# A change to a kernel

A Trainium2 kernel in Tile. Each change is traced through the code before it is run; then its result is given, and at the end why.

## The inputs

From the reference program:

~~~python
kernel_name = 'mk_gnn_resnorm_d1_gnn_r16_0762b3'
~~~

The reference program's inputs, by name, type and shape:

~~~text
x: float32 [512, 768]
src: int32 [16896]
dst: int32 [16896]
L0_gnn_W1: float32 [768, 6144]
L0_gnn_a_src1: float32 [8, 768]
L0_gnn_a_dst1: float32 [8, 768]
L0_gnn_b1: float32 [6144]
L0_gnn_W2: float32 [6144, 768]
L0_gnn_a_src2: float32 [1, 768]
L0_gnn_a_dst2: float32 [1, 768]
L0_gnn_b2: float32 [768]
~~~

## The kernel

This version passes the check below. Lines that stand in the diff are not repeated here, as marked.

~~~python
from contextlib import ExitStack
import concourse.bass as bass
import concourse.tile as tile
from concourse import mybir
from concourse._compat import with_exitstack
from concourse.masks import make_identity
F32 = mybir.dt.float32
F16 = mybir.dt.float16
BF16 = mybir.dt.bfloat16
I32 = mybir.dt.int32
AF = mybir.ActivationFunctionType
ALU = mybir.AluOpType
AX = mybir.AxisListType
NEG_SLOPE = 0.2
EPS_DEN = 1e-16
EPS_LN = 1e-5
NO_EDGE = -1e30
@with_exitstack
def kernel_body(
    ctx: ExitStack,
    tc: tile.TileContext,
    x: bass.AP,
    src: bass.AP,
    dst: bass.AP,
    w1: bass.AP,
    a_src1: bass.AP,
    a_dst1: bass.AP,
    b1: bass.AP,
    w2: bass.AP,
    a_src2: bass.AP,
    a_dst2: bass.AP,
    b2: bass.AP,
    out: bass.AP,
):
    nc = tc.nc
    P = 128
    N, D = x.shape
    H = a_src1.shape[0]
    E = src.shape[0]
    NT = N // P
    DC = D // P
    HALF = D // 2
    EC = E // P
    EH = EC // 2
    HK = DC // 2
    HN = N // 2
    L, R = slice(0, HALF), slice(HALF, D)
    assert N == NT * P and NT == 4 and D == DC * P and E == EC * P and EC == 2 * EH and EH <= P
    assert N <= 512 and HALF <= 512 and DC == 2 * HK
    const = ctx.enter_context(tc.tile_pool(name="const", bufs=1))
    keep = ctx.enter_context(tc.tile_pool(name="keep", bufs=1))
# ... lines 52 to 64 stand in the diff
        t_ = hpool.tile([P, NT, D], F32, name="hs")
        for t in range(NT):
            nc.sync.dma_start(t_[:, t, :], x[t * P:(t + 1) * P, :])
        return t_
    W1, W2, A = {}, {}, {}
    def load_w(W, h, slot, m):
        W[h] = []
        for r in range(2):
            w = wpool.tile([P, HK, D], F32, name=f"{slot}{r}")
            for k in range(r * HK, (r + 1) * HK):
                nc.sync.dma_start(w[:, k - r * HK, :], m[k * P:(k + 1) * P, :])
            W[h].append(w)
        t1 = wpool.tile([P, HK, HALF], F32, name=f"{slot}t1")
        upper = m[:HK * P, :].rearrange("(k p) d -> p k d", p=P)
        nc.sync.dma_start(t1, upper[:, :, L])
        nc.gpsimd.dma_start(t1, upper[:, :, R], accum_op=ALU.add)
        W[h].append(t1)
        def rest():
            nc.gpsimd.dma_start(W[h][0][:, :, R], m[HK * P:, R].rearrange("(k p) d -> p k d", p=P),
                                accum_op=ALU.add)
        return rest
    def load_w1(h, slot="w1"):
        return load_w(W1, h, slot, w1[:, h * D:(h + 1) * D])
    def load_w2(h, slot="w2"):
        return load_w(W2, h, slot, w2[h * D:(h + 1) * D, :])
# ... lines 90 to 96 stand in the diff
    W1[0] = [wpool.tile([P, HK, D], F32, name=f"w1{r}") for r in range(2)]
    for tiles, cols in (((2,), L), ((3,), R), ((0, 1), None)):
        for t in tiles:
            nc.scalar.dma_start(x_sb[:, t, :], x[t * P:(t + 1) * P, :])
        if cols is not None:
# ... lines 102 to 115 stand in the diff
    make_identity(nc, ident)
    eps_ln = const.tile([P, 1], F32, name="eps_ln")
    nc.vector.memset(eps_ln, EPS_LN)
    ones = const.tile([P, 1], F32, name="ones")
    nc.vector.memset(ones, 1.0)
    picks = const.tile([P, 2], F32, name="picks")
    for j in range(2):
        nc.vector.tensor_reduce(picks[:, j:j + 1], ident.rearrange("p (j k) -> p k j", k=32)[:, j, :], axis=AX.X,
# ... lines 124 to 132 stand in the diff
            nc.tensor.transpose(psi[:, (2 * j + r) * EH:(2 * j + r + 1) * EH], idx_f[:, j, r, :],
                                ident[:EH, :EH])
    nc.vector.tensor_copy(idx, psi[:, :2 * EC].rearrange("p (j c) -> p j c", j=2))
# ... lines 136 to 142 stand in the diff
            runs.append([c, c])
# ... lines 144 to 152 stand in the diff
                                   accum_out=stray)
    pst = tr.tile([P, 512], F32, name="tr")
    nc.tensor.matmul(pst[:1, :1], stray, ones, start=True, stop=True)
    flag = const.tile([1, 1], I32, name="flag")
    nc.vector.tensor_copy(flag, pst[:1, :1])
    cnt = keep.tile([P, NT, N], F32, name="cnt")
    absent = keep.tile([P, NT, N], BF16, name="absent")
    xT = keep.tile([P, DC, N], F32, name="xT")
    xS = keep.tile([P, 3, HK, HN], F32, name="xS")
    scr = keep.tile([P, D], BF16, name="scr")
    V = keep.tile([P, DC, 2], F32, name="V")
    al2 = keep.tile([P, 2, NT], F32, name="al2")
    own2 = keep.tile([P, NT], F32, name="own2")
    def left(aT, s):
        a11, a12 = aT[:, :HK, :HN], aT[:, HK:, :HN]
        a21, a22 = aT[:, :HK, HN:], aT[:, HK:, HN:]
        tt = nc.vector.tensor_tensor
        return dict(P1=a11, P2=a12, P3=s[:, 2], P4=a22, P5=s[:, 0], P6=s[:, 1], P7=a21), [
            lambda: tt(s[:, 0], a21, a22, op=ALU.subtract),
            lambda: tt(s[:, 1], s[:, 0], a11, op=ALU.subtract),
            lambda: tt(a21, a11, a21, op=ALU.subtract),
            lambda: tt(s[:, 2], a12, s[:, 1], op=ALU.add),
        ]
    def right(W_, slot):
        lo, hi, t1 = W_
        b11, t3, b21, b22 = lo[:, :, L], lo[:, :, R], hi[:, :, L], hi[:, :, R]
        t2, t4 = (wpool.tile([P, HK, HALF], F32, name=f"{slot}t{j}") for j in (2, 4))
        tt = nc.vector.tensor_tensor
        return dict(P1=b11, P2=b21, P3=b22, P4=t4, P5=t1, P6=t2, P7=t3), [
            lambda: tt(t2, t1, b22, op=ALU.add),
            lambda: tt(t4, t2, b21, op=ALU.add),
        ]
    def product(ps, A_, B_, p, i, start):
        for k in range(HK):
            nc.tensor.matmul(ps[:, :HALF], A_[p][:, k, i * P:(i + 1) * P], B_[p][:, k, :],
                             start=start and k == 0, stop=k == HK - 1, skip_group_check=True)
    HS, AL, BC = {}, {}, {}
    def new_alpha(h):
        AL[h] = (small.tile([P, NT], F32, name="al_s"), small.tile([P, NT], F32, name="al_d"))
    def logits(h, feats, t):
        for al, a, sign in zip(AL[h], A[h], (1.0, -1.0)):
            nc.vector.scalar_tensor_tensor(scr, feats[:, t, :], sign, a, op0=ALU.mult,
                                           op1=ALU.mult, accum_out=al[:, t:t + 1])
    def projection(h, XA, B_):
        HS[h] = hs = hpool.tile([P, NT, D], F32, name="hs")
        new_alpha(h)
        bank = {}
        tt = nc.vector.tensor_tensor
        def pair(p, i, start, empty):
            def multiply():
                if start:
                    bank[i] = mm.tile([P, 512], F32, name="mm")
                product(bank[i], XA, B_, p, i, start)
            return multiply, lambda: empty(i, bank[i][:, :HALF])
        steps = [
            ("P1", True, lambda i, ps: nc.scalar.copy(hs[:, 2 + i, L], ps)),
            ("P2", False, lambda i, ps: nc.scalar.copy(hs[:, i, L], ps)),
            ("P6", True, lambda i, ps: tt(hs[:, i, R], hs[:, 2 + i, L], ps, op=ALU.add)),
            ("P7", True, lambda i, ps: tt(hs[:, 2 + i, R], hs[:, i, R], ps, op=ALU.add)),
            ("P4", False, lambda i, ps: tt(hs[:, 2 + i, L], hs[:, i, R], ps, op=ALU.add)),
            ("P5", True, lambda i, ps: tt(hs[:, 2 + i, R], ps, hs[:, 2 + i, R], op=ALU.subtract)),
            ("P3", False, lambda i, ps: tt(hs[:, i, R], ps, hs[:, i, R], op=ALU.subtract)),
        ]
        return [pair(p, i, start, empty) for p, start, empty in steps for i in range(2)]
    def second(h, A_, B_):
        bank = {}
        def pair(p, i, start, acc, new):
            def multiply():
                if start:
                    bank[i] = mm.tile([P, 512], F32, name="mm")
                product(bank[i], A_, B_, p, i, start)
            def empty():
                a, ps = acc(i), bank[i][:, :HALF]
                if new and (h == 0 or h == H - 1 and p == "P1"):
                    nc.vector.tensor_scalar(a, ps, -1.0 if p == "P7" else 1.0, None, op0=ALU.mult)
                else:
                    nc.vector.tensor_tensor(a, a, ps, op=ALU.subtract if p == "P7" else ALU.add)
            return multiply, empty
        steps = [
            ("P1", True, lambda i: u2[:, i, :], True),
            ("P2", False, lambda i: h2[:, i, L], True),
            ("P6", True, lambda i: u2[:, i, :], False),
            ("P7", True, lambda i: h2[:, 2 + i, R], True),
            ("P4", False, lambda i: h2[:, 2 + i, L], True),
            ("P5", True, lambda i: h2[:, 2 + i, R], False),
# ... lines 238 to 243 stand in the diff
            for j, k in enumerate(ks):
                nc.tensor.transpose(ps[:, j * P:(j + 1) * P], x_sb[:, t, k * P:(k + 1) * P], ident)
            nc.scalar.copy(xT[:, ks.start:ks.stop, t * P:(t + 1) * P],
                           ps[:, :len(ks) * P].rearrange("p (k n) -> p k n", n=P))
    b1T = const.tile([P, H * DC], F32, name="b1T")
    nb1T = const.tile([P, H * DC], F32, name="nb1T")
    def counted(t, ps):
        nc.scalar.copy(cnt[:, t, :], ps[:, :N])
        nc.scalar.activation(absent[:, t, :], ps[:, :N], AF.Relu, bias=far, scale=NO_EDGE)
    def whole_projection(h):
        HS[h] = hs = hpool.tile([P, NT, D], F32, name="hs")
        new_alpha(h)
        bank = {}
        def step(t, cols, r):
            def multiply():
                if r == 0:
                    bank[t, cols.start] = mm.tile([P, 512], F32, name="mm")
                ps = bank[t, cols.start][:, :HALF]
                for k in range(HK):
                    nc.tensor.matmul(ps, xT[:, r * HK + k, t * P:(t + 1) * P], W1[h][r][:, k, cols],
                                     start=r == 0 and k == 0, stop=r == 1 and k == HK - 1)
                if r == 1:
                    nc.scalar.copy(hs[:, t, cols], ps)
# ... lines 267 to 273 stand in the diff
            nc.tensor.transpose(BC[h][:, t * P:(t + 1) * P],
                                AL[h][0][:, t:t + 1].to_broadcast([P, P]), ident)
    def lift(h, t):
        q = qpool.tile([P, N], F32, name="q")
# ... lines 278 to 380 stand in the diff
    def rank(q, t):
        nmax = small.tile([P, 1], F32, name="nmax")
        nc.vector.tensor_tensor_reduce(out=q, in0=q, in1=absent[:, t, :], scale=1.0, scalar=-NO_EDGE,
                                       op0=ALU.add, op1=ALU.min, accum_out=nmax)
        nc.scalar.activation(q, q, AF.Exp, bias=nmax, scale=-1.0)
        return q
    def weigh(q, t, scale=True):
        den = small.tile([P, 1], F32, name="den")
        nc.vector.scalar_tensor_tensor(q, q, 1.0, cnt[:, t, :], op0=ALU.mult, op1=ALU.mult,
                                       accum_out=den)
        rden = small.tile([P, 1], F32, name="rden")
        nc.vector.tensor_scalar(rden, den, EPS_DEN, None, op0=ALU.add)
        nc.vector.reciprocal(rden, rden)
        if scale:
            nc.vector.tensor_scalar(q, q, rden, None, op0=ALU.mult)
        return rden
    def turn(q, t):
        ps = tr.tile([P, 512], F32, name="tr")
# ... lines 399 to 416 stand in the diff
        pairs[n][0]()
        if n > 4:
            pairs[n - 1][1]()
# ... lines 420 to 459 stand in the diff
        spread(h + 1)
        pairs[2][0]()
        gsums[2]()
        pairs[3][0]()
        gsums[3]()
        pairs[2][1]()
        pairs[3][1]()
        q = []
        for n in range(2, 7):
            for m, _ in pairs[2 * n:2 * n + 2]:
                m()
            if n < 6:
                q.append(scores(h + 1, n - 2))
            if n > 2:
                weigh(q[n - 3], n - 3)
            for _, e in pairs[2 * n:2 * n + 2]:
                e()
        if h + 2 < H:
            load_w2(h + 1)()
        if h + 2 < H:
            B_, sums = right(W1[h + 2], "w1")
            pairs = projection(h + 2, XA, B_)
            B2, sums2 = right(W2[h + 1], "w2")
            for n in range(14):
# ... lines 484 to 493 stand in the diff
        else:
            for t in range(NT):
                turn(q[t], t)
# ... lines 497 to 508 stand in the diff
        finish.append(aggregate(H - 1, c))
# ... lines 510 to 516 stand in the diff
            sums2.pop(0)()
    rows = tr.tile([P, 512], F32, name="tr")
    nc.vector.memset(rows, 0.0)
    def add_rows(lhsT, rhs, j, cols, start, stop):
        nc.tensor.matmul(rows[32 * j:32 * j + 2, cols], lhsT, rhs, start=start, stop=stop,
                         tile_position=(0, 32 * j), skip_group_check=True)
    every = slice(0, N)
    pairs = second(H - 1, GA, B2)
    pairs[0][0]()
    for c in range(4):
        add_rows(V[:, c, :], gT[:, c, :], c, every, True, c == 3)
    pairs[1][0]()
    pairs[0][1]()
    finish.pop(0)()
    for c in (4, 5):
# ... lines 532 to 538 stand in the diff
    pairs[1][1]()
    pairs[2][0]()
    BC[H] = bc.tile([P, 512], F32, name="bc")
    nc.tensor.matmul(BC[H][:, :N], picks[:, 0:1].to_broadcast([P, P]), row2, start=True, stop=True)
    own = tr.tile([P, 512], F32, name="tr")
    for t in range(NT):
        nc.tensor.matmul(own[:, t:t + 1], row2[:, t * P:(t + 1) * P], picks[:, 1:2], start=True, stop=True)
    gsums[2]()
    pairs[3][0]()
    gsums[3]()
    nc.vector.tensor_copy(own2, own[:, :NT])
    AL[H] = (None, own2)
    pairs[2][1]()
    pairs[3][1]()
    q, rden = [], []
    for n in range(2, 7):
        for m, _ in pairs[2 * n:2 * n + 2]:
# ... lines 556 to 571 stand in the diff
        for g, cols in enumerate((L, R)):
            ps = mm.tile([P, 512], F32, name="mm")
            for s in (2, 3, 0, 1):
                nc.tensor.matmul(ps[:, :HALF], PT[:, s, t * P:(t + 1) * P], h2[:, s, cols],
                                 start=(s == 2), stop=(s == 1))
            if t == g == 0:
                turn(q[3], 3)
# ... lines 579 to 584 stand in the diff
        nc.scalar.activation(rstd, mv[:, 1:2], AF.Sqrt, bias=eps_ln)
        nc.vector.reciprocal(rstd, rstd)
        nc.vector.tensor_scalar(y[:, t, :], y[:, t, :], mv[:, 0:1], rstd, op0=ALU.subtract, op1=ALU.mult)
        nc.sync.dma_start(out[t * P:(t + 1) * P, :], y[:, t, :])
_INS = ['x', 'src', 'dst', 'L0_gnn_W1', 'L0_gnn_a_src1', 'L0_gnn_a_dst1', 'L0_gnn_b1',
        'L0_gnn_W2', 'L0_gnn_a_src2', 'L0_gnn_a_dst2', 'L0_gnn_b2']
_OUTS = [((512, 768), 'float32')]
def kernel(**inputs):
    import numpy as _np
    import concourse.bacc as _bacc
    import concourse.tile as _tile
    from concourse import mybir as _mybir
    from concourse.bass_utils import run_bass_kernel_spmd as _run
    nc = _bacc.Bacc("TRN2", target_bir_lowering=False, num_devices=1)
    arrays, args = {}, []
    for name in _INS:
        a = _np.ascontiguousarray(inputs[name])
        arrays[f"in_{name}_dram"] = a
        args.append(nc.dram_tensor(f"in_{name}_dram", a.shape, _mybir.dt.from_np(a.dtype), kind="ExternalInput").ap())
    for i, (shape, dtype) in enumerate(_OUTS):
        dt = _mybir.dt.from_np(_np.dtype(dtype))
        args.append(nc.dram_tensor(f"out_{i}_dram", shape, dt, kind="ExternalOutput").ap())
    with _tile.TileContext(nc) as tc:
        kernel_body(tc, *args)
    r = _run(nc, [arrays], core_ids=[0])
    got = tuple(r.results[0][f"out_{i}_dram"] for i in range(len(_OUTS)))
    return got[0]
~~~

## The check

Each version is built for the chip and then run in the instruction-level simulator with its race detector on. The run must end, and the outputs must be finite and agree with the reference within bounds. A version can fail by a data race, a semaphore race, a deadlock, NaN or inf, wrong values, a read of memory that it has not written, or a refusal by the build. The simulator fills memory that was never written with NaN and refuses most reads of bytes that still belong to an earlier tile. Tile gives a tile its slot at its first write; tiles of one tag take their slots in the order in which the code first writes them, while other ready work may be reordered; a deadlock over slots is found when the kernel is built.

## Change 1, to the kernel above

~~~diff
--- before.py
+++ after.py
@@ -52,13 +52,16 @@
     wpool = ctx.enter_context(tc.tile_pool(name="weights", bufs=1))
     hpool = ctx.enter_context(tc.tile_pool(name="hpool", bufs=2))
     small = ctx.enter_context(tc.tile_pool(name="small", bufs=4))
+    qpool = ctx.enter_context(tc.tile_pool(name="qpool", bufs=4))
+    counting = ExitStack()
+    ohp = counting.enter_context(tc.tile_pool(name="onehot", bufs=1))
     mm = ctx.enter_context(tc.tile_pool(name="mm", bufs=5, space=bass.MemoryType.PSUM))
     tr = ctx.enter_context(tc.tile_pool(name="tr", bufs=2, space=bass.MemoryType.PSUM))
     bc = ctx.enter_context(tc.tile_pool(name="bc", bufs=1, space=bass.MemoryType.PSUM))
     ctx.enter_context(tc.manual_schedule())
     def row_bcast(ap_row):
         return bass.AP(tensor=ap_row.tensor, offset=ap_row.offset, ap=[[0, P], [1, D]])
-    idx_i = const.tile([EH, 2, 2, P], I32, name="idx_i")
+    idx_i = ohp.tile([EH, 2, 2, P], I32, name="idx_i")
     for j, v in enumerate((dst, src)):
         nc.sync.dma_start(idx_i[:, j], v.rearrange("(r c p) -> c r p", p=P, c=EH))
     def load_x():
@@ -90,7 +93,7 @@
     def load_a(h, a_s, a_d):
         A[h] = []
         for name, a in (("a_s", a_s), ("a_d", a_d)):
-            v = wpool.tile([P, D], F32, name=name, bufs=2)
+            v = wpool.tile([P, D], F32, name=name)
             nc.sync.dma_start(v, row_bcast(a))
             A[h].append(v)
     x_sb = hpool.tile([P, NT, D], F32, name="hs")
@@ -102,14 +105,10 @@
             for r in range(2):
                 nc.sync.dma_start(W1[0][r][:, :, cols],
                                   w1[r * HK * P:(r + 1) * HK * P, cols].rearrange("(k p) d -> p k d", p=P))
-    b1_rows = const.tile([H * DC, P], F32, name="b1_rows")
+    b1_rows = ohp.tile([H * DC, P], F32, name="b1_rows")
     nc.sync.dma_start(b1_rows, b1.rearrange("(j p) -> j p", p=P))
-    load_w1(1, "w2")()
     load_a(0, a_src1[0], a_dst1[0])
-    load_a(1, a_src1[1], a_dst1[1])
-    b2_bc = const.tile([P, D], F32, name="b2_bc")
-    nc.sync.dma_start(b2_bc, row_bcast(b2))
-    nodes = const.tile([P, N], F16, name="nodes")
+    nodes = ohp.tile([P, N], F16, name="nodes")
     nc.gpsimd.iota(nodes, pattern=[[1, N]], base=0, channel_multiplier=0,
                    allow_small_or_imprecise_dtypes=True)
     ident = const.tile([P, P], F32, name="ident")
@@ -124,9 +123,9 @@
                                 op=ALU.add)
     far = const.tile([P, 1], F32, name="far")
     nc.vector.memset(far, -NO_EDGE)
-    idx_f = const.tile([EH, 2, 2, P], F32, name="idx_f")
+    idx_f = ohp.tile([EH, 2, 2, P], F32, name="idx_f")
     nc.vector.tensor_copy(idx_f, idx_i)
-    idx = const.tile([P, 2, EC], F32, name="idx")
+    idx = ohp.tile([P, 2, EC], F32, name="idx")
     psi = tr.tile([P, 512], F32, name="tr")
     for j in range(2):
         for r in range(2):
@@ -136,7 +135,7 @@
     B = 32
     W = 2 * B
     first = [min(max(round(((c + 0.5) * P * N / E) / B - 1), 0), N // B - 2) for c in range(EC)]
-    base = const.tile([P, EC], F32, name="base")
+    base = ohp.tile([P, EC], F32, name="base")
     runs = []
     for c in range(EC):
         if not runs or first[c] != first[runs[-1][0]]:
@@ -144,9 +143,9 @@
         runs[-1][1] = c + 1
     for lo, hi in runs:
         nc.gpsimd.memset(base[:, lo:hi], float(first[lo] * B))
-    rel = const.tile([P, EC], F16, name="rel")
+    rel = ohp.tile([P, EC], F16, name="rel")
     nc.vector.tensor_tensor(rel, idx[:, 0, :], base, op=ALU.subtract)
-    below = const.tile([P, EC], F16, name="below")
+    below = ohp.tile([P, EC], F16, name="below")
     nc.vector.tensor_scalar(below, rel, 0.0, None, op0=ALU.is_lt)
     stray = const.tile([P, 1], F32, name="stray")
     nc.vector.scalar_tensor_tensor(below, rel, float(W), below, op0=ALU.is_ge, op1=ALU.add,
@@ -238,6 +237,7 @@
             ("P3", False, lambda i: h2[:, i, R], True),
         ]
         return [pair(p, i, *rest) for p, *rest in steps for i in range(2)]
+    load_w1(1, "w2")()
     def turn_x(t):
         for ks in (range(4), range(4, DC)):
             ps = mm.tile([P, 512], F32, name="mm")
@@ -267,7 +267,6 @@
             return multiply
         groups = ((2, L), (3, L), (2, R), (3, R), (0, L), (0, R), (1, L), (1, R))
         return [step(t, cols, r) for t, cols in groups for r in range(2)]
-    qpool = ctx.enter_context(tc.tile_pool(name="qpool", bufs=4))
     def spread(h):
         BC[h] = bc.tile([P, 512], F32, name="bc")
         for t in range(NT):
@@ -278,103 +277,104 @@
         nc.scalar.activation(q, BC[h][:, :N], AF.Identity, bias=AL[h][1][:, t:t + 1], scale=-1.0)
         nc.vector.scalar_tensor_tensor(q, q, NEG_SLOPE, q, op0=ALU.mult, op1=ALU.min)
         return q
-    with tc.tile_pool(name="onehot", bufs=4) as ohp:
-        order = []
-        for g in range(NT):
-            rs = [list(range(lo, hi)) for lo, hi in runs if lo * NT // EC == g]
-            while any(rs):
-                order.append([r.pop(0) for r in rs if r])
-        hits = {}
-        for c in range(EC):
-            for k in range(2):
-                hits[first[c] + k] = hits.get(first[c] + k, 0) + 1
-        todo = dict(hits)
-        cps, done = {}, 0
-        od = ohp.tile([P, EC, W], BF16, name="odw", bufs=1)
-        def destinations(lo, hi):
-            hi = min(hi, EC)
-            nc.vector.tensor_tensor(od[:, lo:hi, :],
-                                    rel[:, lo:hi].unsqueeze(2).to_broadcast([P, hi - lo, W]),
-                                    nodes[:, :W].unsqueeze(1).to_broadcast([P, hi - lo, W]),
-                                    op=ALU.is_equal)
-        def sources(wave):
-            hot = {}
+    order = []
+    for g in range(NT):
+        rs = [list(range(lo, hi)) for lo, hi in runs if lo * NT // EC == g]
+        while any(rs):
+            order.append([r.pop(0) for r in rs if r])
+    hits = {}
+    for c in range(EC):
+        for k in range(2):
+            hits[first[c] + k] = hits.get(first[c] + k, 0) + 1
+    todo = dict(hits)
+    cps, done = {}, 0
+    od = ohp.tile([P, EC, W], BF16, name="odw", bufs=1)
+    def destinations(lo, hi):
+        hi = min(hi, EC)
+        nc.vector.tensor_tensor(od[:, lo:hi, :],
+                                rel[:, lo:hi].unsqueeze(2).to_broadcast([P, hi - lo, W]),
+                                nodes[:, :W].unsqueeze(1).to_broadcast([P, hi - lo, W]),
+                                op=ALU.is_equal)
+    def sources(wave):
+        hot = {}
+        for c in wave:
+            hot[c] = ohp.tile([P, N], BF16, name="os", bufs=28)
+            nc.vector.tensor_scalar(hot[c], nodes, idx[:, 1, c:c + 1], None, op0=ALU.is_equal)
+        return hot
+    def count(wave, hot):
+        nonlocal done
+        for k in range(2):
             for c in wave:
-                hot[c] = ohp.tile([P, N], BF16, name="os", bufs=28)
-                nc.vector.tensor_scalar(hot[c], nodes, idx[:, 1, c:c + 1], None, op0=ALU.is_equal)
-            return hot
-        def count(wave, hot):
-            nonlocal done
-            for k in range(2):
-                for c in wave:
-                    b = first[c] + k
-                    t, r = b * B // P, b * B % P
-                    if t not in cps:
-                        cps[t] = tr.tile([P, 512], F32, name="tr")
-                    nc.tensor.matmul(cps[t][r:r + B, :N], od[:, c, k * B:(k + 1) * B], hot[c],
-                                     start=todo[b] == hits[b], stop=todo[b] == 1,
-                                     tile_position=(0, r), skip_group_check=True)
-                    todo[b] -= 1
-            while done < NT and all(todo[b] == 0 for b in range(done * P // B, (done + 1) * P // B)):
-                counted(done, cps[done])
-                done += 1
-        XA, xsums = left(xT, xS)
-        B1, tsums = right(W1[1], "w2")
-        items = whole_projection(0)
-        turns = {0: 2, 2: 3, 6: 0, 10: 1}
-        wholes = len(items)
-        extra = {2: xsums[:1], 3: tsums[:1], 4: [*tsums[1:], lambda: logits(0, HS[0], 2)],
-                 5: [xsums[1], lambda: logits(0, HS[0], 3)], 6: [*xsums[2:], lambda: logits(0, HS[0], 0)],
-                 7: [lambda: logits(0, HS[0], 1)]}
-        BW = 4
-        batches = [order[i:i + BW] for i in range(0, len(order), BW)]
-        pos, ready, quarter = 0, 0, EC // NT
-        for n, batch in enumerate(batches):
-            while ready <= max(c for wave in batch for c in wave):
-                destinations(ready, ready + quarter)
-                ready += quarter
-            hot = [sources(wave) for wave in batch]
-            for f in extra.pop(n, []):
-                f()
-            want = min(2 + ((n + 1) * (wholes + 4) * BW + len(order) - 1) // len(order), wholes + 4)
-            while pos < want:
-                if pos == wholes:
-                    pairs = projection(1, XA, B1)
-                    items += [lambda p=p: (p[0](), p[1]()) for p in pairs[:4]]
-                if pos in turns:
-                    turn_x(turns[pos])
-                items[pos]()
-                pos += 1
-            if n == 2:
-                psb = mm.tile([P, 512], F32, name="mm")
-                nc.tensor.transpose(psb[:, :H * DC], b1_rows, ident[:H * DC, :H * DC])
-                nc.scalar.copy(b1T, psb[:, :H * DC])
-                nc.scalar.activation(nb1T, psb[:, :H * DC], AF.Copy, scale=-1.0)
-            if n + 1 == len(batches):
-                spread(0)
-                q = [lift(0, t) for t in range(NT)]
-            if n == 1:
-                again = nc.values_load(flag[:1, :1], min_val=0, max_val=E)
-            for wave, h_ in zip(batch, hot):
-                count(wave, h_)
-        assert not extra and pos == len(items) and done == NT
-        with tc.If(again != 0):
-            for t in range(NT):
-                ps = mm.tile([P, 512], F32, name="mm")
-                for c in range(EC):
-                    o1 = ohp.tile([P, P], BF16, name="od")
-                    o2 = ohp.tile([P, N], BF16, name="os", bufs=28)
-                    nc.vector.tensor_scalar(o1, nodes[:, t * P:(t + 1) * P], idx[:, 0, c:c + 1], None,
-                                            op0=ALU.is_equal)
-                    nc.vector.tensor_scalar(o2, nodes, idx[:, 1, c:c + 1], None, op0=ALU.is_equal)
-                    nc.tensor.matmul(ps[:, :N], o1, o2, start=c == 0, stop=c == EC - 1)
-                counted(t, ps)
+                b = first[c] + k
+                t, r = b * B // P, b * B % P
+                if t not in cps:
+                    cps[t] = tr.tile([P, 512], F32, name="tr")
+                nc.tensor.matmul(cps[t][r:r + B, :N], od[:, c, k * B:(k + 1) * B], hot[c],
+                                 start=todo[b] == hits[b], stop=todo[b] == 1,
+                                 tile_position=(0, r), skip_group_check=True)
+                todo[b] -= 1
+        while done < NT and all(todo[b] == 0 for b in range(done * P // B, (done + 1) * P // B)):
+            counted(done, cps[done])
+            done += 1
+    XA, xsums = left(xT, xS)
+    B1, tsums = right(W1[1], "w2")
+    items = whole_projection(0)
+    turns = {0: 2, 2: 3, 6: 0, 10: 1}
+    wholes = len(items)
+    extra = {2: xsums[:1], 3: tsums[:1], 4: [*tsums[1:], lambda: logits(0, HS[0], 2)],
+             5: [xsums[1], lambda: logits(0, HS[0], 3)], 6: [*xsums[2:], lambda: logits(0, HS[0], 0)],
+             7: [lambda: logits(0, HS[0], 1)]}
+    BW = 4
+    batches = [order[i:i + BW] for i in range(0, len(order), BW)]
+    pos, ready, quarter = 0, 0, EC // NT
+    for n, batch in enumerate(batches):
+        while ready <= max(c for wave in batch for c in wave):
+            destinations(ready, ready + quarter)
+            ready += quarter
+        hot = [sources(wave) for wave in batch]
+        for f in extra.pop(n, []):
+            f()
+        want = min(2 + ((n + 1) * (wholes + 4) * BW + len(order) - 1) // len(order), wholes + 4)
+        while pos < want:
+            if pos == wholes:
+                pairs = projection(1, XA, B1)
+                items += [lambda p=p: (p[0](), p[1]()) for p in pairs[:4]]
+            if pos in turns:
+                turn_x(turns[pos])
+            items[pos]()
+            pos += 1
+        if n == 2:
+            psb = mm.tile([P, 512], F32, name="mm")
+            nc.tensor.transpose(psb[:, :H * DC], b1_rows, ident[:H * DC, :H * DC])
+            nc.scalar.copy(b1T, psb[:, :H * DC])
+            nc.scalar.activation(nb1T, psb[:, :H * DC], AF.Copy, scale=-1.0)
+        if n + 1 == len(batches):
+            spread(0)
+            q = [lift(0, t) for t in range(NT)]
+        if n == 1:
+            again = nc.values_load(flag[:1, :1], min_val=0, max_val=E)
+        for wave, h_ in zip(batch, hot):
+            count(wave, h_)
+    assert not extra and pos == len(items) and done == NT
+    with tc.If(again != 0):
+        for t in range(NT):
+            ps = mm.tile([P, 512], F32, name="mm")
+            for c in range(EC):
+                o1 = ohp.tile([P, P], BF16, name="od", bufs=4)
+                o2 = ohp.tile([P, N], BF16, name="os", bufs=28)
+                nc.vector.tensor_scalar(o1, nodes[:, t * P:(t + 1) * P], idx[:, 0, c:c + 1], None,
+                                        op0=ALU.is_equal)
+                nc.vector.tensor_scalar(o2, nodes, idx[:, 1, c:c + 1], None, op0=ALU.is_equal)
+                nc.tensor.matmul(ps[:, :N], o1, o2, start=c == 0, stop=c == EC - 1)
+            counted(t, ps)
+    counting.close()
     late = ctx.enter_context(tc.tile_pool(name="late", bufs=1))
     h2 = late.tile([P, NT, D], F32, name="h2")
     u2 = late.tile([P, 2, HALF], F32, name="u2")
     gT = late.tile([P, DC, N], F32, name="gT")
     gS = late.tile([P, 3, HK, HN], F32, name="gS")
     PT = late.tile([P, NT, N], F32, name="PT")
+    pS = late.tile([P, 3, 2, HN], F32, name="pS")
     work = ctx.enter_context(tc.tile_pool(name="work", bufs=2))
     def scores(h, t):
         return rank(lift(h, t), t)
@@ -399,18 +399,87 @@
         for s in range(NT):
             nc.tensor.transpose(ps[:, s * P:(s + 1) * P], q[:, s * P:(s + 1) * P], ident)
         nc.scalar.copy(PT[:, :, t * P:(t + 1) * P], ps[:, :N].rearrange("p (s d) -> p s d", d=P))
+    def elu(h, c, z, cols, name, spare=None):
+        j = h * DC + c
+        n = z.shape[-1]
+        neg = work.tile([P, n], F32, name=f"n{name}")
+        pos = work.tile([P, n], F32, name=f"z{name}", bufs=3 if name == "r" else 2) if spare is None else spare
+        nc.scalar.activation(neg, z, AF.Relu, bias=nb1T[:, j:j + 1], scale=-1.0)
+        nc.scalar.activation(pos, z, AF.Relu, bias=b1T[:, j:j + 1])
+        nc.scalar.activation(neg, neg, AF.Exp, scale=-1.0)
+        return lambda: nc.vector.scalar_tensor_tensor(gT[:, c, cols], neg, -1.0, pos, op0=ALU.add, op1=ALU.add)
     def aggregate(h, c):
         ps = mm.tile([P, 512], F32, name="mm")
         for s in range(NT):
             nc.tensor.matmul(ps[:, :N], HS[h][:, s, c * P:(c + 1) * P], PT[:, s, :],
                              start=(s == 0), stop=(s == NT - 1))
-        j = h * DC + c
-        neg = work.tile([P, N], F32, name="neg")
-        pos = work.tile([P, N], F32, name="pos")
-        nc.scalar.activation(neg, ps[:, :N], AF.Relu, bias=nb1T[:, j:j + 1], scale=-1.0)
-        nc.scalar.activation(pos, ps[:, :N], AF.Relu, bias=b1T[:, j:j + 1])
-        nc.scalar.activation(neg, neg, AF.Exp, scale=-1.0)
-        return lambda: nc.vector.scalar_tensor_tensor(gT[:, c, :], neg, -1.0, pos, op0=ALU.add, op1=ALU.add)
+        return elu(h, c, ps[:, :N], slice(0, N), "r")
+    near, far_ = slice(0, HN), slice(HN, N)
+    def left_sums(h):
+        hs = HS[h]
+        a11, a12, a21, a22 = hs[:, :2, L], hs[:, 2:, L], hs[:, :2, R], hs[:, 2:, R]
+        s1, s2, s4 = (gS.rearrange("p a k n -> p a (k n)")[:, j, :].rearrange("p (k n) -> p k n", k=2)
+                      for j in range(3))
+        tt = nc.vector.tensor_tensor
+        return dict(P1=a11, P2=a12, P3=s4, P4=a22, P5=s1, P6=s2, P7=a21), [
+            lambda: tt(s1, a21, a22, op=ALU.subtract),
+            lambda: tt(s2, s1, a11, op=ALU.subtract),
+            lambda: tt(a21, a11, a21, op=ALU.subtract),
+            lambda: tt(s4, a12, s2, op=ALU.add),
+        ]
+    def right_sums():
+        b11, b12, b21, b22 = PT[:, :2, near], PT[:, :2, far_], PT[:, 2:, near], PT[:, 2:, far_]
+        t1, t2, t4 = pS[:, 0], pS[:, 1], pS[:, 2]
+        tt = nc.vector.tensor_tensor
+        return dict(P1=b11, P2=b21, P3=b22, P4=t4, P5=t1, P6=t2, P7=b12), [
+            lambda: tt(t1, b11, b12, op=ALU.add),
+            lambda: tt(t2, t1, b22, op=ALU.add),
+            lambda: tt(b12, b12, b22, op=ALU.add),
+            lambda: tt(t4, t2, b21, op=ALU.add),
+        ]
+    def mixed(h, A_, B_, between):
+        tt = nc.vector.tensor_tensor
+        bank, u, w, zr = {}, {}, {}, {}
+        finish = []
+        def part(c, j, p, start):
+            ps = bank[c][j // 2][:, j % 2 * HN:(j % 2 + 1) * HN]
+            for k in range(2):
+                nc.tensor.matmul(ps, A_[p][:, k, c * P:(c + 1) * P], B_[p][:, k, :], start=start and k == 0,
+                                 stop=k == 1, skip_group_check=True)
+            return ps
+        def first(c):
+            bank[c] = [mm.tile([P, 512], F32, name="mm") for _ in range(2)]
+            p1 = part(c, 0, "P1", True)
+            u[c] = work.tile([P, HN], F32, name="u")
+            nc.scalar.copy(u[c], p1)
+            p6, p7, p5 = part(c, 1, "P6", True), part(c, 2, "P7", True), part(c, 3, "P5", True)
+            w[c] = work.tile([P, HN], F32, name="w")
+            zr[c] = work.tile([P, N], F32, name="zr", bufs=3)
+            tt(u[c], u[c], p6, op=ALU.add)
+            tt(w[c], u[c], p7, op=ALU.add)
+            tt(zr[c][:, far_], p5, w[c], op=ALU.subtract)
+        def then(c):
+            p2, p4, p3 = part(c, 0, "P2", False), part(c, 2, "P4", False), part(c, 3, "P3", False)
+            now = [elu(h, c, p2, near, "l")]
+            tt(zr[c][:, near], w[c], p4, op=ALU.add)
+            tt(u[c], p3, u[c], op=ALU.subtract)
+            now.append(elu(h, HK + c, zr[c], slice(0, N), "r", spare=zr[c]))
+            now.append(elu(h, c, u[c], far_, "l", spare=u[c]))
+            return now
+        first(0)
+        first(1)
+        between[0]()
+        finish = then(0)
+        first(2)
+        for f in finish:
+            f()
+        between[1]()
+        finish = then(1)
+        last_ = then(2)
+        for f in finish:
+            f()
+        return last_
+    load_a(1, a_src1[1], a_dst1[1])
     for t in range(NT):
         rank(q[t], t)
     for n in range(4, 14):
@@ -420,40 +489,53 @@
         if n in (5, 7, 8, 9):
             t = (5, 7, 8, 9).index(n)
             weigh(q[t], t)
+        if n == 7:
+            AA, sums = left_sums(0)
+            for f in sums[:2]:
+                f()
         if 8 <= n < 12:
             turn(q[n - 8], n - 8)
+        if n == 10:
+            for f in sums[2:]:
+                f()
         if n > 11:
             logits(1, HS[1], n - 10)
     pairs[13][1]()
+    BB, sums = right_sums()
+    for f in sums:
+        f()
     load_w2(0)()
     B2, pending = right(W2[0], "w2")
     for h in range(H - 1):
         if h + 2 < H:
             load_w1(h + 2)()
-            load_a(h + 2, a_src1[h + 2], a_dst1[h + 2])
         else:
             last_sum = load_w2(H - 1, "w1")
-            load_a(H, a_src2[0], a_dst2[0])
+            A[H] = []
+            for j, a in ((2, a_src2[0]), (4, a_dst2[0])):
+                v = wpool.tile([P, HK, HALF], F32, name=f"w1t{j}").rearrange("p k n -> p (k n)")[:, :D]
+                nc.sync.dma_start(v, row_bcast(a))
+                A[H].append(v)
         GA, gsums = left(gT, gS)
-        finish = []
-        for c in range(DC):
-            finish.append(aggregate(h, c))
-            if c:
-                finish.pop(0)()
-            if c in (0, 2 if h + 2 < H else 1):
-                logits(h + 1, HS[h + 1], c // 2 if h + 2 < H else c)
-            if h + 2 == H and c > 1:
-                for k in ((0, 1), (2,), (3,), (4, 5))[c - 2]:
+        def rows(t):
+            logits(h + 1, HS[h + 1], t)
+            for f in pending:
+                f()
+            pending.clear()
+            if h + 2 == H:
+                for k in range(t * HK, (t + 1) * HK):
                     for v, a, sign in zip(range(2), A[H], (1.0, -1.0)):
                         nc.vector.scalar_tensor_tensor(scr, W2[H - 1][k // HK][:, k % HK, :], sign, a, op0=ALU.mult,
                                                        op1=ALU.mult, accum_out=V[:, k, v:v + 1])
-            if c > 1 and pending:
-                pending.pop(0)()
+        finish = mixed(h, AA, BB, [lambda: rows(0), lambda: rows(1)])
+        if h + 2 < H:
+            load_a(h + 2, a_src1[h + 2], a_dst1[h + 2])
         pairs = second(h, GA, B2)
         for m, _ in pairs[:2]:
             m()
         pairs[0][1]()
-        finish.pop(0)()
+        for f in finish:
+            f()
         gsums[0]()
         gsums[1]()
         pairs[1][1]()
@@ -484,10 +566,18 @@
                 pairs[n][0]()
                 if n < 2:
                     sums[n]()
+                if n == 1:
+                    AA, sums3 = left_sums(h + 1)
                 pairs[n][1]()
-                if n in (1, 3, 5, 7):
-                    turn(q[n // 2], n // 2)
-                if n in (8, 10):
+                if n < 4:
+                    turn(q[n], n)
+                if 1 <= n < 5:
+                    sums3.pop(0)()
+                if n == 5:
+                    BB, sums3 = right_sums()
+                if 5 <= n < 9:
+                    sums3.pop(0)()
+                if n in (9, 10):
                     sums2.pop(0)()
                 if n in (11, 13):
                     logits(h + 2, HS[h + 2], 2 + (n - 11) // 2)
@@ -497,12 +587,14 @@
             last_sum()
             B2, sums2 = right(W2[H - 1], "w1")
     xr = load_x()
+    b2_bc = wpool.tile([P, HK, D], F32, name="w20")[:, 0, :]
+    nc.sync.dma_start(b2_bc, row_bcast(b2))
     AL[H] = (al2[:, 0, :], al2[:, 1, :])
     GA, gsums = left(gT, gS)
     finish = []
     parts = [(h2[:, 2 + i, L], i, ALU.add) for i in range(2)] + [
         (h2[:, j + i, R], i, ALU.subtract) for j in (2, 0) for i in range(2)]
-    def fold():
+    def fold(parts):
         for part, i, op in parts:
             nc.vector.tensor_tensor(part, part, u2[:, i, :], op=op)
     for c in range(DC):
@@ -510,7 +602,7 @@
         if c:
             finish.pop(0)()
         if c == 0:
-            fold()
+            fold(parts)
         elif c < 5:
             logits(H, h2, c - 1)
         if c in (2, 4):
@@ -532,7 +624,7 @@
         add_rows(V[:, c, :], gT[:, c, :], c - 4, every, False, True)
     for t in range(NT):
         add_rows(al2[:, :, t], ident, 2, slice(t * P, (t + 1) * P), False, t == NT - 1)
-    row2 = work.tile([P, N], F32, name="neg")
+    row2 = work.tile([P, N], F32, name="nr")
     nc.scalar.copy(row2, rows[:, :N])
     gsums[0]()
     gsums[1]()
@@ -556,16 +648,20 @@
             m()
         if n < 6:
             q.append(scores(H, n - 2))
+        empty = [e for _, e in pairs[2 * n:2 * n + 2]]
+        empty[0]()
         if n > 2:
             rden.append(weigh(q[n - 3], n - 3, scale=False))
-        for _, e in pairs[2 * n:2 * n + 2]:
-            e()
-        if n == 2:
-            fold()
+        empty[1]()
+        if n == 3:
+            fold(parts[:2])
+        elif n == 4:
+            fold(parts[2:])
         if n > 3:
             turn(q[n - 4], n - 4)
-    for t in range(NT):
-        nc.gpsimd.tensor_tensor(xr[:, t, :], xr[:, t, :], b2_bc, op=ALU.add)
+    def bias(t):
+        nc.vector.tensor_tensor(xr[:, t, :], xr[:, t, :], b2_bc, op=ALU.add)
+    bias(0)
     y = hpool.tile([P, NT, D], F32, name="hs")
     for t in range(NT):
         st = small.tile([P, 2, nc.vector.BN_STATS_DIM], F32, name="st")
@@ -579,6 +675,8 @@
             nc.vector.scalar_tensor_tensor(y[:, t, cols], ps[:, :HALF], rden[t], xr[:, t, cols],
                                            op0=ALU.mult, op1=ALU.add)
             nc.vector.bn_stats(st[:, g, :], y[:, t, cols])
+            if g == 0 and t + 1 < NT:
+                bias(t + 1)
         mv = small.tile([P, nc.vector.BN_AGGR_DIM], F32, name="mv")
         nc.vector.bn_aggr(mv, st)
         rstd = small.tile([P, 1], F32, name="rstd")
~~~

### Trace

1. Hunks in order.
 - `qpool` moves up. `ohp` opens early under `counting`, and the index tiles move into it.
 - `a_s`/`a_d` drop to one slot. `load_w1(1, "w2")`, `load_a(1)` and the `b2_bc` load move later.
 - The counting loop is dedented, and `counting.close()` precedes `late`, which gains `pS`.
 - `aggregate` is split into `elu` plus matmuls. New are `left_sums`, `right_sums` and `mixed`, with tags `u`, `w`, `zr`, `nl`, `zl`, `nr` and two `mm` banks per chunk.
 - The head loop calls `mixed`; `A[H]` moves into tags `w1t2`, `w1t4`; `b2_bc` moves into `w20`.
 - `fold` takes its parts; the bias add moves from GpSimd to VectorE.

2. The pool moves. `ohp` is the last SBUF pool opened before the PSUM pools and is closed before `late`. Does anything read its tiles after that? `idx`, `nodes` and `od` are last read inside `with tc.If(again != 0)`. `b1_rows` is read at `n == 2`, and what survives is `b1T` and `nb1T`, in `const`. Nothing reads them after `counting.close()`.

3. One slot for `a_s`. `load_a(0)` is read by `logits(0, …)` in extras 4 to 7. `load_a(1, …)` stands after the whole loop. `logits(1)` runs for t = 2, 3 at n = 12, 13 and for t = 0, 1 in `rows`. The next `load_a(h + 2)` comes after `mixed`, which has called both. Every reader precedes the next writer in code.

4. `A[H]` in `w1t2`/`w1t4`. Each slot is 3·384 = 1152 floats and 768 are used; the DMA writes exactly the `[:, :D]` view that is read. The earlier tenants, the sums from `right(W1[H-1], "w1")`, finished with their projection one trip before.
 The later tenant is `right(W2[H - 1], "w1")`, whose first sum writes the new `w1t2` tile at c = 2, while `logits(H, h2, c - 1)` still reads `A[H][0]` at c = 3 and 4. Is that a cycle? The new tile waits for those logits, but the logits need only `h2`, `A[H]` and `scr`, none of which depends on the new `t2`. They are ready work that may be reordered ahead of the waiting sum, and the order of first writes within the tag is kept. It would be a cycle only if VectorE were held to code order. That is a doubt, with no data cycle behind it.

5. `b2_bc` in `w20`. The earlier tenant `W2[H-2][0]` is used by `second(H-2)`, whose pairs are all issued inside the last trip. `W2[H-1]` sits in the `w1` slots. Only row 0 is written and only row 0 is read. `bias(0)` comes before `y`, and `bias(t+1)` is issued at g = 0 of trip t, before trip t+1 reads `xr[:, t+1]`. Both operands are SBUF tiles starting at partition 0, so the Trainium skill's VectorE warning about two inputs in different quadrants does not apply.

6. Sums. `left_sums` views `gS` as [P,3,768], each slice becoming [P,2,384], matching `hs[:, :2, L]`. Its sum 3 rewrites `a21`, after sum 1 has read it. `right_sums` uses `PT` halves [P,2,256]; t1 reads `b12` before the third lambda replaces it. `pS` is [P,3,2,256]. Shapes agree, and `gS` is reused by `gsums` only after `mixed`.

7. Slots in `mixed`. `first(0)` and `first(1)` take four of five `mm` banks. `then(0)` empties both of chunk 0's banks before `first(2)` needs two. `zr` has three slots for three chunks; `u` and `w` have two, and chunk 0's are finished by the deferred `for f in finish` placed after `first(2)`. For `first(2)`, u[2] waits for the `elu` lambda reading `u[0]`, which is coded after `first(2)`. That lambda needs only ScalarE results of `then(0)`, so again it is ready work and there is no data cycle.

8. What the products must yield. From `projection`: P1 start, then P2 without start into the same bank gives P1+P2. U2 = P1+P6. U3 = U2+P7. P4 without start onto P7 gives U2+(P7+P4). P5 start gives P5−U3, then P3 on top gives (P5+P3)−U2. There P1 and P6 never share a live bank, because `if start` takes a new tile.

9. Bits in `mixed`, chunk c = 0. `part` places j in `bank[c][j // 2]`, columns `j % 2 * HN`. So j = 0, 1 share bank A (columns 0–255 and 256–511, 2 KiB exactly), and j = 2, 3 share bank B. Issue order on TensorE:
 - P1, j=0, start: clears all of A, then writes and sets columns 0–255; k=1 accumulates.
 - P6, j=1, start=True: clears all of A again, including columns 0–255, then sets 256–511.
 - P7, j=2, start: clears B and sets 0–255.
 - P5, j=3, start: clears B and sets 256–511.
 - P2, j=0, no start: k=0 finds clear bits and overwrites P1; k=1 adds. Columns 0–255 hold P2 alone.
 - P4, j=2, no start: bits clear, so it overwrites P7 and holds P4 alone.
 - P3, j=3, no start: bits set, so it holds P5+P3.
 The Trainium skill's PSUM page states this: `first_mm` clears the bits of the whole 2 KiB bank over the written quadrants, and a later matmul without it overwrites there, with no error. `skip_group_check=True` silences the group check.

10. Do the consumers expect that? `tt(zr[c][:, near], w[c], p4, op=ALU.add)` has w = U3, so it needs P4 alone, and that holds. `tt(u[c], p3, u[c], …)` needs P5+P3, and that holds. `now = [elu(h, c, p2, near, "l")]` needs P1+P2 but gets P2 alone. P1 survives only in `u[c]`, which has become P1+P6 and is not added here. If instead a start cleared only its own columns, P2 would be right but `w + p4` would count P7 twice. Under either reading one quadrant is wrong.

11. Size. The lost P1 is `a11·b11`: sources in tiles 0–1 aggregated into destinations 0–255, for channels c = 0..2, in every trip `for h in range(H - 1)`. About half of each such aggregate is gone before the ELU. The values stay finite, since they are partial sums, and flow through `gT` into `second` and the output.

12. Elsewhere. The reads of `p1`, `p6`, `p7` and `p5` are ordered before later writes by Tile's same-bank tracking. `elu` outputs cover `gT[:, c]` near and far, and `gT[:, HK + c]` over `slice(0, N)`, so all six chunks are written. In `elu`, `spare=zr[c]` is read as `z` by the `neg` activation before `pos` overwrites it.

13. Weighing. The forecast is finite wrong values: P6's start flag clears P1's bits in the shared bank, so P2 replaces P1 instead of adding, on every schedule. The slot inversion of step 4 would be met earlier, at the build, but only if VectorE kept strict code order; it ranks below the certain fault.

Verdict before the run: it gives wrong values (chance of passing: 4 in 100).

### Result

The version deadlocked.

~~~text
DeadlockException: Deadlock detected!
Tile a_s_3844 (needed by I-3845, InstDMACopy from kernel.py::97) is waiting for a slot of tag 'a_s' (without tag= or offset=, a tile's tag is its name) of pool 'weights' (bufs=1); all of that tag's slots are held by a_s_3570.
Tile u_3781 (needed by I-3782, InstTensorCopy from kernel.py::454) is waiting for a slot of tag 'u' (without tag= or offset=, a tile's tag is its name) of pool 'work' (bufs=2); all of that tag's slots are held by u_3722, u_3739.
If the tiles on a line above must be live at the same time, raise bufs= for their tag or give some of them another tag.
  line 705, in kernel: with _tile.TileContext(nc) as tc:
~~~

## Trying a fix

`u_3781` is `u[2]` at the `nc.scalar.copy` in `first(2)`; `u_3722` and `u_3739` are `u[0]` and `u[1]`. The last reader of `u[0]` is a `finish` lambda coded after `first(2)`. Under `manual_schedule`, VectorE stops first at the sum on `u[2]`, which awaits that copy. `a_s_3844` only follows: `a_s_3570` awaits `rows(1)`. Step 7 dismissed this order. Running `finish` first closes it without space.

Likewise `then(2)` takes `nl` before `then(1)` is finished, and `w1t2` is written at c=2 before the logits at c=3, 4. Two faults are hidden: P6's start (step 9), and `second`'s P1 reading `gT[:, 2, near]` before the returned lambdas write it.

~~~diff
--- before.py
+++ after.py
@@ -453,5 +453,5 @@
             u[c] = work.tile([P, HN], F32, name="u")
             nc.scalar.copy(u[c], p1)
-            p6, p7, p5 = part(c, 1, "P6", True), part(c, 2, "P7", True), part(c, 3, "P5", True)
+            p6, p7, p5 = part(c, 1, "P6", False), part(c, 2, "P7", True), part(c, 3, "P5", True)
             w[c] = work.tile([P, HN], F32, name="w")
             zr[c] = work.tile([P, N], F32, name="zr", bufs=3)
@@ -471,13 +471,12 @@
         between[0]()
         finish = then(0)
-        first(2)
         for f in finish:
             f()
+        first(2)
         between[1]()
         finish = then(1)
-        last_ = then(2)
         for f in finish:
             f()
-        return last_
+        return then(2)
     load_a(1, a_src1[1], a_dst1[1])
     for t in range(NT):
@@ -532,9 +531,9 @@
             load_a(h + 2, a_src1[h + 2], a_dst1[h + 2])
         pairs = second(h, GA, B2)
+        for f in finish:
+            f()
         for m, _ in pairs[:2]:
             m()
         pairs[0][1]()
-        for f in finish:
-            f()
         gsums[0]()
         gsums[1]()
@@ -606,5 +605,5 @@
         elif c < 5:
             logits(H, h2, c - 1)
-        if c in (2, 4):
+        if c in (4, 5):
             sums2.pop(0)()
     rows = tr.tile([P, 512], F32, name="tr")
~~~

Each slot's last reader now precedes its next writer in code, so VectorE meets no inversion. P1's start has cleared its whole bank, so P6 without start overwrites its own columns and leaves P1's bits for P2; P5's start still lets P4 overwrite P7. `gT` is complete before `second`. No tile grows. A further fault in the left-out lines, or a limit on space, is the remaining risk; a pass is likelier than not. Chance of passing: 77 in 100.

The patched version passed the check.

The run confirms that the patched version builds and gives right values in the simulator; it was not run on a chip. No run tested a hunk alone, so the hunks for P6, `w1t2` and `gT` are not proven singly. The patch cures the deadlock: on VectorE the lambdas of `finish` now stand before the sums of `first(2)`. "Likewise `then(2)` takes `nl`" overstates: VectorE's work in `then(2)` needs no `nl` tile, so moving `then(2)` behind the second `finish` adds unneeded order.

## Why change 1 failed

The rule comes from the code and the message: under `ctx.enter_context(tc.manual_schedule())` each engine evidently keeps code order, so a slot wait is fatal when every slot of the tag is held by a tile whose last reader stands, on its engine, behind work that needs the waiting tile. Before the change, `aggregate` filled two slots each of `neg` and `pos` on ScalarE, and `finish.pop(0)()` ran the older lambda before the next chunk took a third.

On a chip. The build stops while the instructions are being ordered, so no program exists and nothing reaches a chip.

The trace in hindsight. Step 7 met this exact place and closed it with "so again it is ready work", assuming that VectorE would be reordered. It also counted `w` with `u`, but the last reader of w[0], `tt(zr[c][:, near], w[c], p4, op=ALU.add)`, stands in `then(0)`, ahead of `first(2)`, so `w` has no part in the cycle. The first hunk's context prints `ctx.enter_context(tc.manual_schedule())`, which the trace never weighed.

Step 4 rests on the same assumption: in code order its `w1t2` wait is a second cycle (not run alone). The patched version moves those sums to c = 4 and 5, after the last logits.

Steps 8 to 10 stand by the PSUM page (not run alone); the patched version drops P6's start. Step 11's "The values stay finite", which step 13 repeats, fails by the code: in the first trip P1 of `second` is coded before the lambda that first writes `gT[:, 2, near]`, so it would read a part of `gT` that is not yet written. Step 12 checked that all six chunks are written, not when. Step 13 ranked a run-time fault above a build-time one, which is met first. In step 2, the tile held in the variable `od` is last read in `count`, before the `tc.If`; that step's conclusion stands.

To carry over. Where a kernel enters `tc.manual_schedule()` and a change moves a tile's last reader, or the first write of a later tile of its tag, walk each engine in code order. That reader must not stand behind work on its engine that waits, directly or through another engine, for a later tile that can only take the slot this reader still holds.
